# Two-wave mix-and-scan kernel: schedule of the turned-chunk evacuation on ScalarE and ordering of the shared statistics PSUM bank at the wave handover

A Trainium2 kernel in raw Bass, reviewed for correctness before it was run.

## The reference

~~~python
import numpy as np
import jax
import jax.numpy as jnp
def _softmax(x, axis=-1):
    return jax.nn.softmax(x, axis=axis)
def _gelu(x):
    return jax.nn.gelu(x, approximate=True)
def _silu(x):
    return jax.nn.silu(x)
def _sigmoid(x):
    return jax.nn.sigmoid(x)
def _layernorm(x, axis=-1, eps=1e-05):
    m = jnp.mean(x, axis=axis, keepdims=True)
    v = jnp.var(x, axis=axis, keepdims=True)
    return (x - m) / jnp.sqrt(v + eps)
def _scatter_add(tgt, idx, src, axis=0):
    return tgt.at[idx].add(src)
def _segment_sum(src, seg, n):
    return jax.ops.segment_sum(src, seg, n)
kernel_name = 'mk_conv_preact_d2_conv_nhwc128_r2_40e1d7'
def setup_inputs(seed: int=0):
    np.random.seed(seed)
    _w = jnp.asarray
    def _rec_inputs():
        import jax
        import jax.numpy as jnp
        _gk = jax.random.key(seed)
        x = -7.109e-05 + 0.9999 * jax.random.normal(jax.random.fold_in(_gk, 1), (16, 64, 128, 64), jnp.float32)
        return x
    x = _rec_inputs()
    def _L0_conv_setup():
        import jax, jax.numpy as jnp
        import numpy as np
        GAMMA = 4
        def _rel_indices(n):
            idx = jnp.arange(n, dtype=jnp.float32)
            d = idx[None, :] - idx[:, None]
            return jnp.stack([d, d * d], axis=-1)
        key = jax.random.key(seed)
        k1, k2, k3, k4 = jax.random.split(key, 4)
        b, w, n, c = (16, 64, 128, 64)
        x = jax.random.normal(k1, (b, w, n, c), dtype=jnp.float32)
        att_std = 0.01
        attention_centers = att_std * jax.random.normal(k2, (GAMMA, 1), dtype=jnp.float32)
        attention_spreads = 1.0 + att_std * jax.random.normal(k3, (GAMMA, 1), dtype=jnp.float32)
        token_proj_n_bias = 0.01 * jax.random.normal(k4, (1, n, 1), dtype=jnp.float32)
        return {'x': x, 'attention_centers': attention_centers, 'attention_spreads': attention_spreads, 'token_proj_n_bias': token_proj_n_bias}
    _L0_conv_all = _L0_conv_setup()
    _L0_conv_in = {k: v for k, v in _L0_conv_all.items() if k in ('attention_centers', 'attention_spreads', 'token_proj_n_bias')}
    del _L0_conv_all
    def _L1_conv_setup():
        import jax, jax.numpy as jnp
        import numpy as np
        B, H, W_DIM, C = (8, 64, 128, 64)
        K = 9
        def conv1d_same(y, W):
            return jax.lax.conv_general_dilated(y, W, window_strides=(1,), padding='SAME', dimension_numbers=('NWC', 'WIO', 'NWC'))
        key = jax.random.key(seed)
        kx, kw = jax.random.split(key)
        x = jax.random.normal(kx, (B, H, W_DIM, C), dtype=jnp.float32)
        W = jax.random.normal(kw, (K, C, C), dtype=jnp.float32) * 0.02
        return {'x': x, 'W': W}
    _L1_conv_all = _L1_conv_setup()
    _L1_conv_in = {k: v for k, v in _L1_conv_all.items() if k in ('W',)}
    del _L1_conv_all
    return {'x': x, 'L0_conv_attention_centers': _L0_conv_in['attention_centers'], 'L0_conv_attention_spreads': _L0_conv_in['attention_spreads'], 'L0_conv_token_proj_n_bias': _L0_conv_in['token_proj_n_bias'], 'L1_conv_W': _L1_conv_in['W']}
def reference(x, L0_conv_attention_centers, L0_conv_attention_spreads, L0_conv_token_proj_n_bias, L1_conv_W):
    import jax
    import jax.numpy as jnp
    def _L0_conv_ref(x, attention_centers, attention_spreads, token_proj_n_bias):
        import jax, jax.numpy as jnp
        import numpy as np
        GAMMA = 4
        def _rel_indices(n):
            idx = jnp.arange(n, dtype=jnp.float32)
            d = idx[None, :] - idx[:, None]
            return jnp.stack([d, d * d], axis=-1)
        b, w, n, c = x.shape
        s = attention_centers.shape[0]
        v = c // s
        pos_proj = -0.5 * jnp.concatenate([-2.0 * attention_centers * attention_spreads, attention_spreads], axis=-1)
        rel = _rel_indices(n)
        pos_score = jnp.einsum('mnd,sd->mns', rel, pos_proj)
        posmap = jax.nn.softmax(pos_score, axis=1)
        xr = x.reshape(b, w, n, v, s)
        out = jnp.einsum('mns,bwnvs->bwmvs', posmap, xr)
        out = out + token_proj_n_bias[None, :, :, :, None]
        return out.reshape(b, w, n, c)
    def _L1_conv_ref(x, W):
        import jax, jax.numpy as jnp
        import numpy as np
        B, H, W_DIM, C = (8, 64, 128, 64)
        K = 9
        def conv1d_same(y, W):
            return jax.lax.conv_general_dilated(y, W, window_strides=(1,), padding='SAME', dimension_numbers=('NWC', 'WIO', 'NWC'))
        rows = jnp.moveaxis(x, 1, 0)
        row0 = rows[0]
        def step(carry, row):
            new = row + jax.nn.relu(conv1d_same(carry, W))
            return (new, new)
        _, outs = jax.lax.scan(step, row0, rows[1:])
        out = jnp.concatenate([row0[None], outs], axis=0)
        return jnp.moveaxis(out, 0, 1)
    def _gn(v, G=32, eps=1e-05):
        B_, H_, W_, C_ = v.shape
        g = v.reshape(B_, H_, W_, G, C_ // G)
        m = jnp.mean(g, axis=(1, 2, 4), keepdims=True)
        s = jnp.var(g, axis=(1, 2, 4), keepdims=True)
        return ((g - m) / jnp.sqrt(s + eps)).reshape(v.shape)
    def _ln_c(v, eps=1e-06):
        m = jnp.mean(v, axis=-1, keepdims=True)
        s = jnp.var(v, axis=-1, keepdims=True)
        return (v - m) / jnp.sqrt(s + eps)
    def _ln_t(v, eps=1e-05):
        m = jnp.mean(v, axis=-1, keepdims=True)
        s = jnp.var(v, axis=-1, keepdims=True)
        return (v - m) / jnp.sqrt(s + eps)
    def _to_tokens(v):
        B_, H_, W_, C_ = v.shape
        return v.reshape(B_, H_ * W_, C_)
    def _from_tokens(t, like):
        return t.reshape(like.shape)
    x = x + _L0_conv_ref(_gn(x), L0_conv_attention_centers, L0_conv_attention_spreads, L0_conv_token_proj_n_bias)
    x = x + _L1_conv_ref(_gn(x), L1_conv_W)
    return x
_drawn_inputs = setup_inputs
def setup_inputs(seed=0):
    import zlib
    import numpy as np
    out = dict(_drawn_inputs(seed))
    spreads = {}
    factors = {'L0_conv_attention_centers': 8.0,
     'L0_conv_attention_spreads': 8.0,
     'L0_conv_token_proj_n_bias': 7.959}
    for name, (base, spread) in spreads.items():
        noise = np.random.default_rng([zlib.crc32(name.encode()), seed]).standard_normal(out[name].shape)
        drawn = base * np.exp(spread * noise) if base else spread * noise
        out[name] = jnp.asarray(drawn.astype(out[name].dtype))
    for name, factor in factors.items():
        out[name] = (out[name] * factor).astype(out[name].dtype)
    return out
~~~

## The kernel before

This version failed with a data race:

~~~text
PsumBankConflict: PSUM bank conflict (core 0): DVE READ(ps_small) and the earlier PE WRITE(ps_small) both use PSUM bank 7, partitions 0-31, and nothing orders them: the earlier instruction is PE instruction #718 and engine DVE is only synchronized with PE instructions through #701. Two engines may not access one 2048-byte PSUM bank within the same 32-partition quadrant at the same time, reads included and whether or not their bytes overlap (here partitions 0-127 on PE and 0-127 on DVE): the bank is one single-ported RAM per partition and the hardware does not arbitrate. On trn2 the NEFF runs to completion and NRT reports TRAINIUM_NC_ERROR_TYPE_PSUM_COLLISION (NRT_EXEC_COMPLETED_WITH_ERR, code 1004), a colliding read can return corrupted data and a colliding Activation or DVE write is mostly dropped; measured for every pairing of a PE write, an Activation read or write and a DVE read or write in one block, clean across quadrants and across banks. Order the two with a semaphore wait, or put them on different banks. (neuron-cc's scheduler fences such pairs, in a pass concourse does not run; Tile serializes the accesses to each PSUM bank.)
Prior Instruction I-4427 :  PE Matmult out=[dt.float32@ps_small_set:[[512, 128], [1, 32]]] in=[dt.float32@st1_set+97:[[192, 128], [3, 32]], dt.float32@inv256_set:[[128, 128], [1, 128]]] start_tensor_calc=False stop_tensor_calc=True tile_size=(128, 128) tile_position=(0, 0)  update:S[mean1_ps]++1
[cut]
~~~

~~~python
import concourse.bass as bass
from concourse import mybir
from contextlib import ExitStack
def mix_and_scan_kernel(nc: bass.Bass, x: bass.AP, centers: bass.AP, spreads: bass.AP,
                        token_bias: bass.AP, conv_w: bass.AP, out: bass.AP):
    f32 = mybir.dt.float32
    f32r = mybir.dt.float32r
    i32 = mybir.dt.int32
    ALU = mybir.AluOpType
    ACT = mybir.ActivationFunctionType
    AX = mybir.AxisListType
    B, H, N, C = x.shape
    S = centers.shape[0]
    V = C // S
    K = conv_w.shape[0]
    PAD = (K - 1) // 2
    P = 128
    J = N // 2
    G = 32
    CG = C // G
    EPS = 1e-5
    D = PAD + 1
    EDGE = PAD // 2
    W = B // 2
    NS = 2
    WS = W // NS
    SW = WS * J
    STEPS = 8
    ITERS = H // STEPS
    CH = 4
    CR = H // CH
    CC = CR * C
    HR = CR // 2
    RG = 4
    HALF_COUNT = H // 2 * CG
    x_nat = x.rearrange("b h (j q) c -> b q j h c", q=2)
    out_pairs = out.rearrange("b h (j q) c -> b h j (q c)", q=2)
    with ExitStack() as ctx:
        def sb(name, shape, dt=f32):
            return ctx.enter_context(nc.sbuf_tensor(name, shape, dt))
        def pb(name):
            return ctx.enter_context(nc.psum_tensor(name, [P, 512], f32))
        def sem(name):
            return ctx.enter_context(nc.semaphore(name))
        x1_paired = sb("x1_paired", [P, H * W * J])
        rows = sb("rows", [P, 2, RG, W, J])
        x_sb = sb("x_sb", [P, H * C])
        x_swap = sb("x_swap", [P, 2, HR, 2, C])
        xs = sb("xs", [P, CC])
        xh = sb("xh", [P, CC], f32r)
        xl = sb("xl", [P, CC], f32r)
        wh = sb("wh", [P, D, P], f32r)
        wl = sb("wl", [P, D, P], f32r)
        mix_h = sb("mix_h", [P, S, P], f32r)
        mix_l = sb("mix_l", [P, S, P], f32r)
        JP = J + 2 * EDGE
        carry_h = [sb(f"carry_h{s}", [P, WS, JP], f32r) for s in range(NS)]
        carry_l = [sb(f"carry_l{s}", [P, WS, JP], f32r) for s in range(NS)]
        carry = [sb(f"carry{s}", [P, SW]) for s in range(NS)]
        total = [sb(f"total{s}", [P, SW]) for s in range(NS)]
        staged = sb("staged", [P, 2, NS * SW])
        ident = sb("ident", [P, P])
        st1 = sb("st1", [P, 2, G, 3])
        dev = sb("dev", [P, 2, G])
        dev2 = sb("dev2", [P, 2, G])
        m2 = sb("m2", [P, 2, G])
        var1 = sb("var1", [P, G])
        rstd1 = sb("rstd1", [P, G])
        rstd1_c = sb("rstd1_c", [P, 2, G, CG])
        mean_rstd = sb("mean_rstd", [P, 2, G, CG])
        shift1 = sb("shift1", [P, 2])
        st2 = sb("st2", [P, 2 * CH, 6])
        mv = sb("mv", [P, 2])
        dev_c = sb("dev_c", [P, 1])
        var_p = sb("var_p", [P, 1])
        var2 = sb("var2", [P, 1])
        rstd2 = sb("rstd2", [P, B])
        shift2 = sb("shift2", [P, B])
        bias_col = sb("bias_col", [P, 1])
        half_power = sb("half_power", [P, G])
        inv256 = sb("inv256", [P, P])
        minus_avg = sb("minus_avg", [P, 1])
        group_avg = sb("group_avg", [P, 2, G, CG])
        w_raw = x1_paired[:, 0:D * P].rearrange("p (d m) -> p d m", d=D)
        at = D * P
        def scratch(n):
            nonlocal at
            at += n
            return x1_paired[:, at - n:at]
        dist = scratch(P)
        dist_i = scratch(P).bitcast(i32)
        dist2 = scratch(P)
        score = scratch(S * P).rearrange("p (s n) -> p s n", s=S)
        lin = scratch(S * P).rearrange("p (s n) -> p s n", s=S)
        prob = scratch(S * P).rearrange("p (s n) -> p s n", s=S)
        posmap = scratch(S * P).rearrange("p (s n) -> p s n", s=S)
        att_row = scratch(2 * S)
        proj_row = scratch(2 * S)
        proj = scratch(2 * S)
        neg_max = scratch(S)
        peak = scratch(S)
        exp_sum = scratch(S)
        inv_sum = scratch(S)
        ones_row = scratch(P)
        group_of = scratch(G)
        ps_conv = [pb(f"ps_conv{s}") for s in range(NS)]
        ps_mix = [pb(f"ps_mix{n}") for n in range(2)]
        ps_in = [pb(f"ps_in{n}") for n in range(2)]
        ps_out = pb("ps_out")
        ps_small = pb("ps_small")
        mean1 = ps_small[:, 0:G]
        var1_ps = ps_small[:, G:2 * G]
        shift1_ps = ps_small[:, 64:65]
        mean2 = ps_small[:, 66:67]
        var2_ps = ps_small[:, 68:69]
        w_loaded = sem("w_loaded")
        small_loaded = sem("small_loaded")
        w_zeroed = sem("w_zeroed")
        w_high = sem("w_high")
        setup_dve = sem("setup_dve")
        consts = sem("consts")
        pool_chain = sem("pool_chain")
        pool_consts = sem("pool_consts")
        proj_ps = sem("proj_ps")
        score_ready = sem("score_ready")
        prob_ready = sem("prob_ready")
        posmap_ready = sem("posmap_ready")
        posmap_t = sem("posmap_t")
        mix_high = sem("mix_high")
        setup_done = sem("setup_done")
        x_loaded = [sem(f"x_loaded{c}") for c in range(CH)]
        swapped = [sem(f"swapped{c}") for c in range(CH)]
        stats1_done = sem("stats1_done")
        mean1_ps = sem("mean1_ps")
        dev_ready = sem("dev_ready")
        dev2_ready = sem("dev2_ready")
        m2_ready = sem("m2_ready")
        var1_in_ps = sem("var1_in_ps")
        var1_ready = sem("var1_ready")
        rstd1_ready = sem("rstd1_ready")
        rstd1_c_ready = sem("rstd1_c_ready")
        mean_rstd_ready = sem("mean_rstd_ready")
        shift1_in_ps = sem("shift1_in_ps")
        shift1_ready = sem("shift1_ready")
        xs_ready = sem("xs_ready")
        xh_ready = sem("xh_ready")
        xl_ready = sem("xl_ready")
        mix_done = [sem(f"mix_done{n}") for n in range(2)]
        x1_done = [sem(f"x1_done{n}") for n in range(2)]
        in_turned = sem("in_turned")
        in_kept = sem("in_kept")
        stats2_done = sem("stats2_done")
        mv_ready = sem("mv_ready")
        mean2_ps = sem("mean2_ps")
        dev_c_ready = sem("dev_c_ready")
        var_p_ready = sem("var_p_ready")
        var2_in_ps = sem("var2_in_ps")
        var2_ready = sem("var2_ready")
        rstd2_ready = sem("rstd2_ready")
        shift2_ready = sem("shift2_ready")
        rows_ready = sem("rows_ready")
        conv_done = [sem(f"conv_done{s}") for s in range(NS)]
        carry_ready = [sem(f"carry_ready{s}") for s in range(NS)]
        high_ready = [sem(f"high_ready{s}") for s in range(NS)]
        low_ready = [sem(f"low_ready{s}") for s in range(NS)]
        total_ready = [sem(f"total_ready{s}") for s in range(NS)]
        out_turned = sem("out_turned")
        out_staged = sem("out_staged")
        stored = [sem(f"stored{n}") for n in range(2)]
        def x1_chunk_half(wave, b, c, u):
            if wave == 1:
                v = x1_paired[:, bass.ds(b * (H * J) + c * CR * J, CR * J)]
                v = v.rearrange("p (r h j) -> p h r j", r=2, j=J)
                return v[:, RG * u:RG * u + RG, :, :]
            v = x1_paired[:, :].rearrange("p (h w j) -> p h w j", w=W, j=J)
            v = v[:, c * CR:(c + 1) * CR, bass.ds(b, 1), :]
            v = v.rearrange("p (r h) w j -> p h r (w j)", r=2)
            return v[:, RG * u:RG * u + RG, :, :]
        def x1_rows(wave, it, row, n, b0, nb):
            if wave == 0:
                v = x1_paired[:, bass.ds(it * (STEPS * W * J) + row * W * J, n * W * J)]
                return v.rearrange("p (h w j) -> p h w j", h=n, w=W)[:, :, b0:b0 + nb, :]
            v = x1_paired[:, :].rearrange("p (w h j) -> p h w j", w=W, j=J)
            return v[:, bass.ds(it * STEPS + row, n), b0:b0 + nb, :]
        def alone(eng, done):
            eng.wait_ge(done, 1)
        def held(eng, n):
            return n if isinstance(n, int) else eng.to_reg(n)
        def is_zero(n):
            return isinstance(n, int) and n == 0
        def is_last(it):
            return isinstance(it, int) and it == ITERS - 1
        block = ctx.enter_context(nc.Block())
        @block.sync
        def _(sp):
            def load_chunk(b, c):
                for q in range(2):
                    src = x_nat[bass.ds(b, 1), q, :, c * CR:(c + 1) * CR, :]
                    sp.dma_start(x_sb[q * J:(q + 1) * J, c * CC:(c + 1) * CC].rearrange("j (h c) -> j h c", c=C),
                                 src.rearrange("b j h c -> (b j) h c")).then_inc(x_loaded[c], 16)
            def swap_chunk(b, c):
                n = b * CH + c
                mixed, turned = held(sp, n + 1), held(sp, 2 * (n - 1))
                alone(sp, w_zeroed)
                for m in range(2):
                    sp.wait_ge(x1_done[m], mixed)
                if not (isinstance(b, int) and n < 2):
                    sp.wait_ge(in_turned, turned)
                for q in range(2):
                    for r in range(2):
                        src = x_sb[q * J:(q + 1) * J, c * CC + r * HR * C:c * CC + (r + 1) * HR * C]
                        sp.dma_start(x_swap[r * J:(r + 1) * J, c % 2, :, q, :],
                                     src.rearrange("j (h c) -> j h c", c=C)).then_inc(swapped[c], 16)
            def batch(b, more):
                for c in range(CH):
                    swap_chunk(b, c)
                    if more:
                        copied = held(sp, (b + 1) * 64)
                        alone(sp, w_zeroed)
                        sp.wait_ge(swapped[c], copied)
                        load_chunk(b + 1, c)
            for c in range(CH):
                load_chunk(0, c)
            sp.wait_ge(w_zeroed, 1)
            for q in range(2):
                for o in range(2):
                    ds = [d for d in range(D) if 0 <= 2 * d + q - o < K]
                    k0 = 2 * ds[0] + q - o
                    sp.dma_start(w_raw[q * C:(q + 1) * C, ds[0]:ds[-1] + 1, o * C:(o + 1) * C],
                                 conv_w[k0:k0 + 2 * len(ds) - 1:2, :, :].rearrange("k c o -> c k o")
                                 ).then_inc(w_loaded, 16)
            batch(0, True)
            with sp.Fori(1, W) as b:
                batch(b, True)
            batch(W, True)
            with sp.Fori(W + 1, B - 1) as b:
                batch(b, True)
            batch(B - 1, False)
        @block.gpsimd
        def _(pool):
            nc.gpsimd.memset(ident[:, :], 0.0).then_inc(pool_chain, 1)
            nc.gpsimd.memset(group_of, 0.0).then_inc(pool_chain, 1)
            pool.wait_ge(pool_chain, 2)
            nc.gpsimd.affine_select(out=ident[:, :], in_=ident[:, :], compare_op=ALU.not_equal, fill=1.0,
                                    base=0, pattern=[[-1, P]], channel_multiplier=1).then_inc(pool_consts, 1)
            n = 2
            for q in range(2):
                for e in range(CG):
                    nc.gpsimd.affine_select(out=group_of, in_=group_of, compare_op=ALU.not_equal,
                                            fill=1.0 / (2 * CG), base=-(q * C + e), pattern=[[-CG, G]],
                                            channel_multiplier=1).then_inc(pool_chain, 1)
                    n += 1
                    pool.wait_ge(pool_chain, n)
            for q in range(2):
                for e in range(CG):
                    nc.gpsimd.tensor_copy(group_avg[:, q, :, e], group_of).then_inc(pool_consts, 1)
            nc.gpsimd.iota(dist_i, pattern=[[1, 2], [2, J]], base=0,
                           channel_multiplier=-1).then_inc(pool_consts, 1)
            def rstd1_of(b):
                pool.wait_ge(var1_ready, b + 1)
                if not is_zero(b):
                    pool.wait_ge(mean_rstd_ready, b)
                nc.gpsimd.tensor_tensor(rstd1[:, :], var1[:, :], half_power[:, :], ALU.pow).then_inc(rstd1_ready, 1)
                alone(pool, consts)
                pool.wait_ge(rstd1_ready, b + 1)
                for q in range(2):
                    nc.gpsimd.tensor_copy(rstd1_c[:, q, :, :],
                                          rstd1[:, :].unsqueeze(2).to_broadcast([P, G, CG])
                                          ).then_inc(rstd1_c_ready, 1)
                pool.wait_ge(rstd1_c_ready, 2 * b + 2)
            def scale_chunk(b, c):
                src = x_sb[:, c * CC:(c + 1) * CC].rearrange("p (h c) -> p h c", c=C)
                r = rstd1_c[:, 0, :, :].rearrange("p g e -> p (g e)").unsqueeze(1).to_broadcast([P, CR, C])
                nc.gpsimd.tensor_tensor(xs[:, :].rearrange("p (h c) -> p h c", c=C), src, r,
                                        ALU.mult).then_inc(xs_ready, 1)
            def low_chunk(b, c):
                n = b * CH + c
                pool.wait_ge(xh_ready, n + 1)
                if not is_zero(n):
                    for m in range(2):
                        pool.wait_ge(mix_done[m], n)
                nc.gpsimd.tensor_tensor(xl[:, :], xs[:, :], xh[:, :].bitcast(f32), ALU.subtract).then_inc(xl_ready, 1)
                pool.wait_ge(xl_ready, n + 1)
            def rstd2_of(b):
                pool.wait_ge(var2_ready, b + 1)
                nc.gpsimd.tensor_tensor(rstd2[:, bass.ds(b, 1)], var2[:, :], half_power[:, 0:1],
                                        ALU.pow).then_inc(rstd2_ready, 1)
            def prep(b, i, prev):
                if i == 0:
                    rstd1_of(b)
                if 1 <= i <= CH:
                    low_chunk(b, i - 1)
                if i < CH:
                    scale_chunk(b, i)
                if i == 3 and prev:
                    rstd2_of(b - 1)
            def add_carry(wave, it, i, s):
                t = (it + wave * ITERS) * STEPS + i
                pool.wait_ge(carry_ready[s], t + 1)
                if not is_zero(t):
                    pool.wait_ge(out_turned, t)
                nc.gpsimd.tensor_tensor(total[s][:, :].rearrange("p (w j) -> p w j", w=WS),
                                        x1_rows(wave, it, i, 1, s * WS, WS)[:, 0, :, :],
                                        carry[s][:, :].rearrange("p (w j) -> p w j", w=WS),
                                        ALU.add).then_inc(total_ready[s], 1)
            def iteration(wave, it, b, prev):
                for i in range(STEPS):
                    for s in range(NS):
                        add_carry(wave, it, i, s)
                    if b is not None:
                        prep(b, i, prev)
            pool.wait_ge(consts, 1)
            for i in range(STEPS):
                prep(0, i, False)
            with pool.Fori(1, W) as b:
                for i in range(STEPS):
                    prep(b, i, True)
            rstd2_of(W - 1)
            iteration(0, 0, W, False)
            with pool.Fori(1, ITERS - 1) as it:
                iteration(0, it, it + W, True)
            iteration(0, ITERS - 1, B - 1, True)
            rstd2_of(B - 1)
            with pool.Fori(0, ITERS) as it:
                iteration(1, it, None, False)
        @block.scalar
        def _(act):
            act.dma_start(att_row[0:1, 0:S], centers.rearrange("s a -> a s")).then_inc(small_loaded, 16)
            act.dma_start(att_row[0:1, S:2 * S], spreads.rearrange("s a -> a s")).then_inc(small_loaded, 16)
            for q in range(2):
                act.dma_start(bias_col[q * J:(q + 1) * J, :],
                              token_bias.rearrange("a (j q) e -> q j (a e)", q=2)[q, :, :],
                              allow_slow_non_contiguous=True).then_inc(small_loaded, 16)
            for s in range(S):
                act.wait_ge(score_ready, s + 1)
                nc.scalar.activation(prob[:, s, :], score[:, s, :], ACT.Exp, bias=neg_max[:, s:s + 1],
                                     accum_out=exp_sum[:, s:s + 1]).then_inc(prob_ready, 1)
            def high_chunk(b, c):
                n = b * CH + c
                act.wait_ge(xs_ready, n + 1)
                if not is_zero(n):
                    for m in range(2):
                        act.wait_ge(mix_done[m], n)
                nc.scalar.activation(xh[:, :], xs[:, :], ACT.Copy).then_inc(xh_ready, 1)
            def keep_in(b, wave, bw, c, free):
                n = b * CH + c
                act.wait_ge(shift1_ready, b + 1)
                if free is not None:
                    for s in range(NS):
                        act.wait_ge(total_ready[s], free)
                for u in range(2):
                    half = held(act, 2 * n + u + 1)
                    alone(act, setup_done)
                    act.wait_ge(in_turned, half)
                    nc.scalar.activation(x1_chunk_half(wave, bw, c, u),
                                         ps_in[u][:, :].rearrange("p (h r j) -> p h r j", h=RG, r=2),
                                         ACT.Identity, bias=shift1[:, 0:1]).then_inc(in_kept, 1)
            def prep(b, wave, bw, i, prev, it):
                def over(steps):
                    return None if it is None else it * STEPS + steps
                if i == 0 and prev:
                    keep_in(b - 1, wave, bw - 1, 3, over(0))
                if 1 <= i <= CH:
                    high_chunk(b, i - 1)
                if i >= CH + 1:
                    keep_in(b, wave, bw, i - CH - 1, over(2 * (i - CH)))
            def norm_rows(wave, it, g, w):
                t = (it + wave * ITERS) * STEPS + g * RG
                if not (isinstance(t, int) and t < 2 * RG):
                    used = held(act, t - RG)
                    alone(act, setup_done)
                    for s in range(NS):
                        act.wait_ge(carry_ready[s], used)
                b = wave * W + w
                nc.scalar.activation(rows[:, g, :, w, :], x1_rows(wave, it, g * RG, RG, w, 1)[:, :, 0, :],
                                     ACT.Identity, scale=rstd2[:, b:b + 1],
                                     bias=shift2[:, b:b + 1]).then_inc(rows_ready, 1)
            def stage_out(t, buf):
                act.wait_ge(out_turned, t)
                if not (isinstance(t, int) and t <= 2):
                    act.wait_ge(stored[buf], (t - 1 - buf) * 16)
                nc.scalar.activation(staged[:, buf, :], ps_out[:, :], ACT.Copy).then_inc(out_staged, 1)
            def store_row(wave, h, t, buf):
                act.wait_ge(out_staged, t)
                src = staged[:, buf, :].rearrange("p (m f) -> p m f", f=P)
                for e in range(2):
                    dst = out_pairs[wave * W + e:(wave + 1) * W:2, bass.ds(h, 1), :, :]
                    act.dma_start(dst.rearrange("m h j f -> (h j) m f"),
                                  src[e * J:(e + 1) * J, :, :]).then_inc(stored[buf], 16)
            def iteration(wave, it, b, prev):
                first, last = is_zero(it), is_last(it)
                for i in range(STEPS):
                    t = (it + wave * ITERS) * STEPS + i
                    begins = first and i == 0
                    for s in range(NS):
                        if not (last and i == STEPS - 1):
                            act.wait_ge(carry_ready[s], t + 1)
                            nc.scalar.activation(carry_h[s][:, :, EDGE:EDGE + J],
                                                 carry[s][:, :].rearrange("p (w j) -> p w j", w=WS),
                                                 ACT.Copy).then_inc(high_ready[s], 1)
                        if s == 0 and not begins:
                            stage_out(t, (i + 1) % 2)
                        if s == 1 and not begins:
                            store_row(wave, it * STEPS + i - 1, t, (i + 1) % 2)
                        if not (last and i >= RG):
                            norm_rows(wave, it + i // RG, 1 - i // RG, (i % RG) * NS + s)
                    if b is not None:
                        prep(b, 1, it, i, prev, it)
            act.wait_ge(setup_done, 1)
            for i in range(STEPS):
                prep(0, 0, 0, i, False, None)
            with act.Fori(1, W) as b:
                for i in range(STEPS):
                    prep(b, 0, b, i, True, None)
            keep_in(W - 1, 0, W - 1, 3, None)
            act.wait_ge(shift2_ready, W)
            for w in range(W):
                norm_rows(0, 0, 0, w)
            iteration(0, 0, W, False)
            with act.Fori(1, ITERS - 1) as it:
                iteration(0, it, it + W, True)
            iteration(0, ITERS - 1, B - 1, True)
            keep_in(B - 1, 1, W - 1, 3, H)
            stage_out(H, 1)
            store_row(0, H - 1, H, 1)
            act.wait_ge(shift2_ready, B)
            for w in range(W):
                norm_rows(1, 0, 0, w)
            iteration(1, 0, None, False)
            with act.Fori(1, ITERS - 1) as it:
                iteration(1, it, None, False)
            iteration(1, ITERS - 1, None, False)
            stage_out(2 * H, 1)
            store_row(1, H - 1, 2 * H, 1)
            for n in range(2):
                act.wait_ge(stored[n], 2 * H // 2 * 32)
        @block.vector
        def _(dve):
            nc.vector.memset(w_raw, 0.0).then_inc(w_zeroed, 1)
            nc.vector.memset(half_power[:, :], -0.5).then_inc(consts, 1)
            nc.vector.memset(ones_row, 1.0)
            nc.vector.memset(inv256[:, :], 1.0 / (2 * P))
            nc.vector.memset(minus_avg[:, :], -1.0 / P)
            for s in range(NS):
                nc.vector.memset(carry_h[s][:, :, :].bitcast(f32), 0.0).then_inc(high_ready[s], 1)
                nc.vector.memset(carry_l[s][:, :, :].bitcast(f32), 0.0).then_inc(low_ready[s], 1)
            def stats1(b, half, first, count):
                for c in (2 * half, 2 * half + 1):
                    dve.wait_ge(x_loaded[c], 32 * (b + 1))
                v = x_sb[:, 2 * half * CC:2 * (half + 1) * CC]
                v = v.rearrange("p (h m g e) -> p m h e g", m=G // 2, g=2, e=CG)
                for m in range(first, first + count):
                    ins = nc.vector.bn_stats(st1[:, half, 2 * m:2 * m + 2, :].rearrange("p g k -> p (g k)"),
                                             v[:, m, :, :, :])
                if half == 1 and first + count == G // 2:
                    ins.then_inc(stats1_done, 1)
            for half in range(2):
                stats1(0, half, 0, G // 2)
            dve.wait_ge(small_loaded, 64)
            dve.wait_ge(pool_consts, 2 + 2 * CG)
            nc.vector.tensor_tensor(proj_row[0:1, 0:S], att_row[0:1, 0:S], att_row[0:1, S:2 * S], ALU.mult)
            nc.vector.tensor_scalar(proj_row[0:1, S:2 * S], att_row[0:1, S:2 * S], -0.5, None,
                                    ALU.mult).then_inc(setup_dve, 1)
            nc.vector.tensor_copy(dist, dist_i).then_inc(setup_dve, 1)
            dve.wait_ge(setup_dve, 2)
            nc.vector.tensor_tensor(dist2, dist, dist, ALU.mult).then_inc(setup_dve, 1)
            dve.wait_ge(proj_ps, 1)
            nc.vector.tensor_copy(proj, ps_small[:, 0:2 * S]).then_inc(setup_dve, 1)
            dve.wait_ge(setup_dve, 4)
            for s in range(S):
                nc.vector.tensor_scalar(lin[:, s, :], dist, proj[:, s:s + 1], None, ALU.mult).then_inc(setup_dve, 1)
            dve.wait_ge(setup_dve, 4 + S)
            for s in range(S):
                nc.vector.scalar_tensor_tensor(score[:, s, :], dist2, proj[:, S + s:S + s + 1], lin[:, s, :],
                                               ALU.mult, ALU.add).then_inc(setup_dve, 1)
            dve.wait_ge(setup_dve, 4 + 2 * S)
            nc.vector.reduce_max(peak, score, AX.X).then_inc(setup_dve, 1)
            dve.wait_ge(setup_dve, 5 + 2 * S)
            nc.vector.tensor_scalar(neg_max, peak, -1.0, None, ALU.mult).then_inc(score_ready, S)
            dve.wait_ge(prob_ready, S)
            nc.vector.reciprocal(inv_sum, exp_sum).then_inc(setup_dve, 1)
            dve.wait_ge(setup_dve, 6 + 2 * S)
            for s in range(S):
                nc.vector.tensor_scalar(posmap[:, s, :], prob[:, s, :], inv_sum[:, s:s + 1], None,
                                        ALU.mult).then_inc(posmap_ready, 1)
            dve.wait_ge(w_loaded, 64)
            nc.vector.tensor_copy(wh[:, :, :], w_raw).then_inc(w_high, 1)
            dve.wait_ge(w_high, 1)
            nc.vector.tensor_tensor(wl[:, :, :], w_raw, wh[:, :, :].bitcast(f32), ALU.subtract)
            dve.wait_ge(posmap_t, 1)
            turned = ps_in[0][:, :].rearrange("p (s j q) -> p s q j", s=S, q=2)
            for s in range(S):
                nc.vector.tensor_copy(mix_h[:, s, :].rearrange("p (q j) -> p q j", q=2), turned[:, s, :, :]
                                      ).then_inc(mix_high, 1)
            dve.wait_ge(mix_high, S)
            for s in range(S):
                ins = nc.vector.tensor_tensor(mix_l[:, s, :].rearrange("p (q j) -> p q j", q=2), turned[:, s, :, :],
                                              mix_h[:, s, :].bitcast(f32).rearrange("p (q j) -> p q j", q=2),
                                              ALU.subtract)
            ins.then_inc(setup_done, 1)
            def spread(row):
                return row.unsqueeze(1).unsqueeze(3).to_broadcast([P, 2, G, CG])
            def deviations1(b):
                dve.wait_ge(mean1_ps, b + 1)
                nc.vector.tensor_tensor(dev[:, :, :], st1[:, :, :, 1],
                                        mean1.unsqueeze(1).to_broadcast([P, 2, G]),
                                        ALU.subtract).then_inc(dev_ready, 1)
                dve.wait_ge(dev_ready, b + 1)
                nc.vector.tensor_tensor(dev2[:, :, :], dev[:, :, :], dev[:, :, :], ALU.mult).then_inc(dev2_ready, 1)
                dve.wait_ge(dev2_ready, b + 1)
                nc.vector.scalar_tensor_tensor(m2[:, :, :], dev2[:, :, :], float(HALF_COUNT), st1[:, :, :, 2],
                                               ALU.mult, ALU.add).then_inc(m2_ready, 1)
            def variance1(b):
                dve.wait_ge(var1_in_ps, b + 1)
                nc.vector.tensor_scalar(var1[:, :], var1_ps, 1.0 / HALF_COUNT, EPS, ALU.mult,
                                        ALU.add).then_inc(var1_ready, 1)
            def mean_rstd1(b):
                dve.wait_ge(rstd1_c_ready, 2 * b + 2)
                nc.vector.tensor_tensor(mean_rstd[:, :, :, :], spread(mean1), rstd1_c[:, :, :, :],
                                        ALU.mult).then_inc(mean_rstd_ready, 1)
            def keep_shift1(b):
                dve.wait_ge(shift1_in_ps, b + 1)
                if not is_zero(b):
                    dve.wait_ge(in_kept, 2 * CH * b)
                nc.vector.tensor_copy(shift1[:, 0:1], shift1_ps).then_inc(shift1_ready, 1)
            def mix_to_x1(b, c, m):
                dve.wait_ge(mix_done[m], b * CH + c + 1)
                for s in (2 * m, 2 * m + 1):
                    v = x_sb[:, c * CC + s:(c + 1) * CC:S]
                    ins = nc.vector.scalar_tensor_tensor(v, ps_mix[m][:, (s % 2) * CR * V:(s % 2 + 1) * CR * V],
                                                         bias_col[:, 0:1], v, ALU.add, ALU.add)
                ins.then_inc(x1_done[m], 1)
            def stats2(b, wave, bw, c, u):
                dve.wait_ge(in_kept, 2 * (b * CH + c) + u + 1)
                nc.vector.bn_stats(st2[:, 2 * c + u, :], x1_chunk_half(wave, bw, c, u)).then_inc(stats2_done, 1)
            def moments2(b):
                alone(dve, consts)
                dve.wait_ge(stats2_done, 2 * CH * (b + 1))
                nc.vector.bn_aggr(mv[:, :], st2[:, :, :].rearrange("p n k -> p (n k)")).then_inc(mv_ready, 1)
            def deviations2(b):
                dve.wait_ge(mean2_ps, b + 1)
                nc.vector.tensor_tensor(dev_c[:, :], mv[:, 0:1], mean2, ALU.subtract).then_inc(dev_c_ready, 1)
                dve.wait_ge(dev_c_ready, b + 1)
                nc.vector.scalar_tensor_tensor(var_p[:, :], dev_c[:, :], dev_c[:, 0:1], mv[:, 1:2],
                                               ALU.mult, ALU.add).then_inc(var_p_ready, 1)
            def variance2(b):
                dve.wait_ge(var2_in_ps, b + 1)
                nc.vector.tensor_scalar(var2[:, :], var2_ps, EPS, None, ALU.add).then_inc(var2_ready, 1)
            def shift2_of(b):
                dve.wait_ge(rstd2_ready, b + 1)
                nc.vector.scalar_tensor_tensor(shift2[:, bass.ds(b, 1)], mean2, -1.0, rstd2[:, bass.ds(b, 1)],
                                               ALU.mult, ALU.mult).then_inc(shift2_ready, 1)
            def prep(b, wave, bw, i, gap, prev, more):
                if i == 0 and gap == 1:
                    deviations1(b)
                if i == 0 and gap >= 2 and prev:
                    stats2(b - 1, wave, bw - 1, 2, gap - 2)
                if i == 0 and gap == 3:
                    variance1(b)
                if i == 1 and gap == 1:
                    mean_rstd1(b)
                if i == 1 and gap >= 2 and prev:
                    stats2(b - 1, wave, bw - 1, 3, gap - 2)
                if i == 1 and gap == 3:
                    keep_shift1(b)
                    if prev:
                        moments2(b - 1)
                if i == 2 and prev:
                    if gap == 1:
                        deviations2(b - 1)
                    if gap == 3:
                        variance2(b - 1)
                if 3 <= i < 3 + CH and gap in (0, 2):
                    mix_to_x1(b, i - 3, gap // 2)
                if i == 3 and gap == 3 and prev:
                    shift2_of(b - 1)
                if i in (6, 7) and gap in (1, 3):
                    stats2(b, wave, bw, i - 6, gap // 2)
                if i in (6, 7) and more:
                    stats1(b + 1, i - 6, G // 8 * gap, G // 8)
            def finish(b, wave, bw):
                for c in (2, 3):
                    for u in range(2):
                        stats2(b, wave, bw, c, u)
                moments2(b)
                deviations2(b)
                variance2(b)
                shift2_of(b)
            def iteration(wave, it, b, prev, more):
                last = is_last(it)
                for i in range(STEPS):
                    t = (it + wave * ITERS) * STEPS + i
                    for s in range(NS):
                        dve.wait_ge(conv_done[s], t + 1)
                        if i % RG == 0:
                            dve.wait_ge(rows_ready, 2 * t + W)
                        if not is_zero(t):
                            dve.wait_ge(total_ready[s], t)
                        nc.vector.scalar_tensor_tensor(
                            carry[s][:, :], ps_conv[s][:, 0:SW], 0.0,
                            rows[:, i // RG, i % RG, s * WS:(s + 1) * WS, :].rearrange("p w j -> p (w j)"),
                            ALU.max, ALU.add).then_inc(carry_ready[s], 1)
                        if b is not None:
                            prep(b, 1, it, i, 2 * s, prev, more)
                        if not (last and i == STEPS - 1):
                            dve.wait_ge(high_ready[s], t + 2)
                            nc.vector.tensor_tensor(carry_l[s][:, :, EDGE:EDGE + J],
                                                    carry[s][:, :].rearrange("p (w j) -> p w j", w=WS),
                                                    carry_h[s][:, :, EDGE:EDGE + J].bitcast(f32),
                                                    ALU.subtract).then_inc(low_ready[s], 1)
                        if b is not None:
                            prep(b, 1, it, i, 2 * s + 1, prev, more)
            for i in range(STEPS):
                for gap in range(4):
                    prep(0, 0, 0, i, gap, False, True)
            with dve.Fori(1, W) as b:
                for i in range(STEPS):
                    for gap in range(4):
                        prep(b, 0, b, i, gap, True, True)
            finish(W - 1, 0, W - 1)
            iteration(0, 0, W, False, True)
            with dve.Fori(1, ITERS - 1) as it:
                iteration(0, it, it + W, True, True)
            iteration(0, ITERS - 1, B - 1, True, False)
            for s in range(NS):
                nc.vector.memset(carry_h[s][:, :, :].bitcast(f32), 0.0).then_inc(high_ready[s], 1)
                nc.vector.memset(carry_l[s][:, :, :].bitcast(f32), 0.0).then_inc(low_ready[s], 1)
            finish(B - 1, 1, W - 1)
            with dve.Fori(0, ITERS - 1) as it:
                iteration(1, it, None, False, False)
            iteration(1, ITERS - 1, None, False, False)
        @block.tensor
        def _(pe):
            pe.wait_ge(setup_dve, 1)
            nc.tensor.matmul(ps_small[:, 0:2 * S], ones_row[0:1, :], proj_row[0:1, :],
                             start=True, stop=True).then_inc(proj_ps, 1)
            pe.wait_ge(posmap_ready, S)
            pe.wait_ge(pool_consts, 1)
            for s in range(S):
                ins = nc.tensor.transpose(ps_in[0][:, s * P:(s + 1) * P], posmap[:, s, :], ident[:, :])
            ins.then_inc(posmap_t, 1)
            pe.wait_ge(setup_done, 1)
            def average(ps, weights, srcs, done):
                for n, v in enumerate(srcs):
                    ins = nc.tensor.matmul(ps, weights, v, start=(n == 0), stop=(n == len(srcs) - 1))
                ins.then_inc(done, 1)
            def mix_chunk(b, c):
                n = b * CH + c
                pe.wait_ge(xl_ready, n + 1)
                for m in range(2):
                    if not is_zero(n):
                        pe.wait_ge(x1_done[m], n)
                    for s in (2 * m, 2 * m + 1):
                        ps = ps_mix[m][:, (s % 2) * CR * V:(s % 2 + 1) * CR * V]
                        nc.tensor.matmul(ps, mix_h[:, s, :], xh[:, s:CC:S], start=True, stop=False)
                        nc.tensor.matmul(ps, mix_h[:, s, :], xl[:, s:CC:S], start=False, stop=False)
                        ins = nc.tensor.matmul(ps, mix_l[:, s, :], xh[:, s:CC:S], start=False, stop=True)
                    ins.then_inc(mix_done[m], 1)
            def turn_in(b, c):
                n = b * CH + c
                pe.wait_ge(swapped[c], 64 * (b + 1))
                for u in range(2):
                    if not is_zero(n):
                        pe.wait_ge(in_kept, 2 * n - 1 + u)
                    for h in range(RG):
                        ins = nc.tensor.transpose(ps_in[u][:, h * P:(h + 1) * P],
                                                  x_swap[:, c % 2, RG * u + h, :, :].rearrange("p q c -> p (q c)"), ident[:, :])
                    ins.then_inc(in_turned, 1)
            def prep(b, i, after, prev):
                if i == 0 and after == 0:
                    pe.wait_ge(stats1_done, b + 1)
                    average(mean1, inv256[:, :], [st1[:, half, :, 1] for half in range(2)], mean1_ps)
                    if prev:
                        turn_in(b - 1, 3)
                if i == 0 and after == 1:
                    pe.wait_ge(m2_ready, b + 1)
                    average(var1_ps, inv256[:, :], [m2[:, half, :] for half in range(2)], var1_in_ps)
                if i == 1 and after == 1:
                    pe.wait_ge(mean_rstd_ready, b + 1)
                    average(shift1_ps, mean_rstd[:, :, :, :].rearrange("p q g e -> p (q g e)"),
                            [minus_avg[:, :]], shift1_in_ps)
                if i == 2 and prev:
                    if after == 0:
                        pe.wait_ge(mv_ready, b)
                        average(mean2, group_avg[:, :, :, :].rearrange("p q g e -> p (q g e)"),
                                [mv[:, 0:1]], mean2_ps)
                    else:
                        pe.wait_ge(var_p_ready, b)
                        average(var2_ps, group_avg[:, :, :, :].rearrange("p q g e -> p (q g e)"),
                                [var_p[:, :]], var2_in_ps)
                if 2 <= i < 2 + CH and after == 1:
                    mix_chunk(b, i - 2)
                if i in (4, 5, 7) and after == 0:
                    turn_in(b, {4: 0, 5: 1, 7: 2}[i])
            def finish(b):
                turn_in(b, 3)
                pe.wait_ge(mv_ready, b + 1)
                average(mean2, group_avg[:, :, :, :].rearrange("p q g e -> p (q g e)"), [mv[:, 0:1]], mean2_ps)
                pe.wait_ge(var_p_ready, b + 1)
                average(var2_ps, group_avg[:, :, :, :].rearrange("p q g e -> p (q g e)"), [var_p[:, :]], var2_in_ps)
            def turn_out(t):
                if not (isinstance(t, int) and t <= 1):
                    pe.wait_ge(out_staged, t - 1)
                for s in range(NS):
                    pe.wait_ge(total_ready[s], t)
                    for m in range(WS // 2):
                        ins = nc.tensor.transpose(ps_out[:, s * SW + m * P:s * SW + (m + 1) * P],
                                                  total[s][:, m * P:(m + 1) * P], ident[:, :])
                ins.then_inc(out_turned, 1)
            def convolve(t, s):
                pe.wait_ge(high_ready[s], t + 1)
                for w in (wh, wl):
                    for d in range(D):
                        nc.tensor.matmul(ps_conv[s][:, 0:SW], w[:, d, :], carry_h[s][:, :, d:d + J],
                                         start=(w is wh and d == 0), stop=False)
                pe.wait_ge(low_ready[s], t + 1)
                for d in range(D):
                    ins = nc.tensor.matmul(ps_conv[s][:, 0:SW], wh[:, d, :], carry_l[s][:, :, d:d + J],
                                           start=False, stop=(d == D - 1))
                ins.then_inc(conv_done[s], 1)
            def iteration(wave, it, b, prev):
                for i in range(STEPS):
                    t = (it + wave * ITERS) * STEPS + i
                    for s in range(NS):
                        convolve(t, s)
                        if s == 0 and not (i == 0 and is_zero(it)):
                            turn_out(t)
                        if b is not None:
                            prep(b, i, s, prev)
            for i in range(STEPS):
                for s in range(2):
                    prep(0, i, s, False)
            with pe.Fori(1, W) as b:
                for i in range(STEPS):
                    for s in range(2):
                        prep(b, i, s, True)
            finish(W - 1)
            iteration(0, 0, W, False)
            with pe.Fori(1, ITERS - 1) as it:
                iteration(0, it, it + W, True)
            iteration(0, ITERS - 1, B - 1, True)
            turn_out(H)
            finish(B - 1)
            iteration(1, 0, None, False)
            with pe.Fori(1, ITERS) as it:
                iteration(1, it, None, False)
            turn_out(2 * H)
_INS = ['x', 'L0_conv_attention_centers', 'L0_conv_attention_spreads', 'L0_conv_token_proj_n_bias', 'L1_conv_W']
_OUTS = [((16, 64, 128, 64), 'float32')]
def kernel(**inputs):
    import numpy as _np
    import concourse.bacc as _bacc
    from concourse import mybir as _mybir
    from concourse.bass_utils import run_bass_kernel_spmd as _run
    nc = _bacc.Bacc("TRN2", target_bir_lowering=False, num_devices=1)
    arrays, args = {}, []
    for name in _INS:
        a = _np.ascontiguousarray(inputs[name])
        arrays[f"in_{name}_dram"] = a
        args.append(nc.dram_tensor(f"in_{name}_dram", a.shape, _mybir.dt.from_np(a.dtype), kind="ExternalInput").ap())
    for i, (shape, dtype) in enumerate(_OUTS):
        dt = _mybir.dt.from_np(_np.dtype(dtype))
        args.append(nc.dram_tensor(f"out_{i}_dram", shape, dt, kind="ExternalOutput").ap())
    mix_and_scan_kernel(nc, *args)
    r = _run(nc, [arrays], core_ids=[0])
    return r.results[0]["out_0_dram"]
~~~

## The change

The kernel group-normalises and position-mixes sixteen batches, then runs a row scan with a 9-tap convolution in two waves of eight. Preparation of the second wave's batches is woven between the scan steps of the first wave. This revision puts one table, `TURN_STEP`, behind both the PE transposes and the ScalarE evacuations, so each turned chunk is evacuated in the step that turns it. It also makes PE hold the first statistics matmul of the second wave until VectorE has finished the previous batch's second normalisation.

~~~diff
--- before.py
+++ after.py
@@ -31,8 +31,9 @@
     CR = H // CH
     CC = CR * C
     HR = CR // 2
     RG = 4
+    TURN_STEP = {4: 0, 5: 1, 7: 2}
     HALF_COUNT = H // 2 * CG
     x_nat = x.rearrange("b h (j q) c -> b q j h c", q=2)
     out_pairs = out.rearrange("b h (j q) c -> b h j (q c)", q=2)
     with ExitStack() as ctx:
@@ -361,10 +362,11 @@
                 if i == 0 and prev:
                     keep_in(b - 1, wave, bw - 1, 3, over(0))
                 if 1 <= i <= CH:
                     high_chunk(b, i - 1)
-                if i >= CH + 1:
-                    keep_in(b, wave, bw, i - CH - 1, over(2 * (i - CH)))
+                if i in TURN_STEP:
+                    c = TURN_STEP[i]
+                    keep_in(b, wave, bw, c, over(2 * (c + 1)))
             def norm_rows(wave, it, g, w):
                 t = (it + wave * ITERS) * STEPS + g * RG
                 if not (isinstance(t, int) and t < 2 * RG):
                     used = held(act, t - RG)
@@ -668,8 +670,10 @@
                     ins.then_inc(in_turned, 1)
             def prep(b, i, after, prev):
                 if i == 0 and after == 0:
                     pe.wait_ge(stats1_done, b + 1)
+                    if not prev and not is_zero(b):
+                        pe.wait_ge(shift2_ready, b)
                     average(mean1, inv256[:, :], [st1[:, half, :, 1] for half in range(2)], mean1_ps)
                     if prev:
                         turn_in(b - 1, 3)
                 if i == 0 and after == 1:
@@ -689,10 +693,10 @@
                         average(var2_ps, group_avg[:, :, :, :].rearrange("p q g e -> p (q g e)"),
                                 [var_p[:, :]], var2_in_ps)
                 if 2 <= i < 2 + CH and after == 1:
                     mix_chunk(b, i - 2)
-                if i in (4, 5, 7) and after == 0:
-                    turn_in(b, {4: 0, 5: 1, 7: 2}[i])
+                if i in TURN_STEP and after == 0:
+                    turn_in(b, TURN_STEP[i])
             def finish(b):
                 turn_in(b, 3)
                 pe.wait_ge(mv_ready, b + 1)
                 average(mean2, group_avg[:, :, :, :].rearrange("p q g e -> p (q g e)"), [mv[:, 0:1]], mean2_ps)
~~~

## The check

The check is the build for the chip, then a run in the instruction-level simulator with its race detector on. The run must end, and the outputs must be finite and agree with the reference within bounds. The ways it can end:

A. it passes
B. a data race: two accesses to the same memory (SBUF, PSUM or DRAM) that nothing orders, a PSUM bank conflict among them
C. a semaphore race: a wait that different increments can meet, or an increment or clear that is not ordered with a wait and can change what the wait sees
D. deadlock or hang: instructions wait on each other for ever, whether the build finds the cycle, the simulator stops, or the run times out
E. NaN or inf turns up in an output or on the way
F. wrong values: finite, but they differ from the reference by more than the check allows
G. a read of memory that was never written or still holds another tile's data, or an access out of bounds
H. the build refuses the kernel: no space, an operand or instruction that the hardware rules do not allow, or a check of the builder such as low-precision accumulation
I. the chip stops the program with an error

## The review, before the run

**The reported conflict (`ps_small`).** PE issues 5 setup instructions, 77 for batch 0, 7×87 in the loop and 10 in `finish(W - 1)`, which is 701. `convolve(0, 0)` adds 15 and the two `mean1` matmuls reach #718. So the racing pair was `mean1` of batch 8 against VectorE's `variance2`/`shift2_of` in `finish(W - 1)`. The new `pe.wait_ge(shift2_ready, b)` with b = 8 needs the eighth `shift2_of`, the last read of that bank. It fires only there: batch 0 is zero and every other call has `prev` true. VectorE runs `finish` before its first scan iteration, and Pool runs `rstd2_of(W - 1)` before its own. The wait therefore closes no cycle.

**Other `ps_small` pairs.**
- `mean1(b)` waits for `stats1_done`, signalled at step 7 gap 3, after `shift2_of` at step 3.
- `var1` waits for `m2_ready`, and `shift1` for `mean_rstd_ready`.
- `mean2` waits for `mv_ready`, which follows `keep_shift1`.
- `var2` waits for `var_p_ready`.
- `finish(B - 1)` has the same guards.

**Evacuation schedule, the riskiest area.** PE's `turn_in(b, 1)` at step 5 runs before `convolve(t, 1)` and waits for chunk 0 in `in_kept`. With the old ScalarE position at the end of step 5, ScalarE first needed `carry_ready[1]` of step 5, which was a cycle inside a scan iteration. Now chunk 0 is kept at the end of step 4, chunk 1 at step 5 and chunk 2 at step 7. Chunk 3 stays at the next step 0.

At step 4 ScalarE first runs `high_chunk(b, 3)`, which needs `mix_done` ≥ 4b+3. That is `mix_chunk(b, 2)` at PE step 4 after stream 1. It needs `x1_done` ≥ 4b+2, from VectorE step 4 gap 2, after `conv_done[1]` of step 4. All of these precede PE step 5. Chunk 2 at step 7 needs chunk 1 kept at step 5. VectorE reads chunk 0 at step 6, chunk 1 at step 7 and chunks 2 and 3 at the next steps 0 and 1, always later.

**Reuse of `x1_paired`.** Wave-1 chunk c of batch `it` lands on wave-0 rows 8·it+2c and 8·it+2c+1. `over(2 * (c + 1))` demands `total_ready` ≥ 8·it+2c+2, exactly those rows consumed, with values unchanged by the edit. ScalarE's `norm_rows` reads them earlier, and the chain `rows_ready`, `carry_ready`, `total_ready` puts that read before the overwrite.

**Other buffers.**
- `ps_in`: `in_kept` ≥ 2n−1+u before PE rewrites it, and `in_turned` ≥ 2n+u+1 before ScalarE reads it.
- `x_swap`: `in_turned` ≥ 2(n−1) frees the buffer used two chunks back.
- `x_sb`: reload follows `swapped[c]`, which follows `x1_done`.
- `ps_mix`: `x1_done[m]` and `mix_done[m]` pair up.
- `ps_conv`: `high_ready` ≥ t+1 follows VectorE's previous read.
- `ps_out`, `total`: `out_staged`, `out_turned` and `total_ready` pair up.
- `rows`: slot reuse waits for `carry_ready` ≥ t−4, and the read needs 2t+8.

**Semaphore counts.** `high_ready` reaches 1+63 in wave 0, and the memset makes 65, which is what step 64 needs. `low_ready` is the same. The two incrementing engines of `high_ready` are separated by `conv_done`/`carry_ready`. `stored[buf]` waits match 32 per row, ending at 64·32 = 2048. `stage_out(H, 1)` needs 992, from 31 stores.

**Layouts and numerics.** The tap index k = 2d+q−o matches the even/odd pairing. Zero carry makes step 0 yield the normalised row 0. Softmax rows sum to one, so the mean shift may be added after mixing. Three high/low products keep fp32r error small. Start flags open no second group in a live accumulation bank.

**Least trust.** The interleaved iterations are the weakest place, above all `turn_in` between the two convolutions. The failed run reached only their first step, so later scan steps are covered here by tracing alone. No cycle or unordered pair was found.

Chances: A 80%, B 6%, C 2%, D 6%, E 0.5%, F 4%, G 0.5%, H 0.5%, I 0.5%.

Forecast: A.

## The result

The version passed the check.

## Why

**The reported bank conflict.** The earlier run stopped at PE #718 on `ps_small`, with VectorE ordered only through #701. PE issues 5 instructions in setup, 77 for batch 0, 7×87 for batches 1 to 7, and 10 in `finish(W - 1)`, which makes 701. `convolve(0, 0)` adds 15 and the two `mean1` matmuls of batch 8 are #717 and #718. #701 is the `var2_ps` matmul of batch 7, so the unordered reads are `variance2` or `shift2_of` in VectorE's `finish(W - 1, 0, W - 1)`.

Nothing else held PE back there. `stats1_done` for batch 8 is signalled before VectorE enters `finish`, and `convolve(0, 0)` needs only memset increments that come still earlier. Inside the loops the same wait suffices, because `shift2_of` runs at step 3 and `stats1` signals at step 7 on the same engine.

The new line is `pe.wait_ge(shift2_ready, b)` with b = 8. Seven increments come from the loop and the eighth from `finish`. `shift2_of` is the bank's last reader, and it waits on `rstd2_ready`, which itself follows `var2_ready`. So `variance2` is covered too. It is the only changed line that orders this pair.

Small slips would have broken it:
- Waiting on `var2_ready` would leave the `mean2` read in `shift2_of` unordered.
- Waiting for `b + 1` would hang: the ninth increment is batch 8's, in the next iteration, which PE must reach first.
- Dropping `not prev` would hang: at step 0 of batch b only b−1 increments exist, and the next needs `mean2`, which PE writes at step 2.

None of these was run.

**The evacuation schedule.** In PE code order at step 5, `turn_in(b, 1)` stands between `convolve(t, 0)` and `convolve(t, 1)`. In ScalarE code order, `prep` stands after the waits on `carry_ready[1]` of that step. With the old condition `if i >= CH + 1:`, chunk 0 was kept in step 5's `prep`. PE at `turn_in(b, 1)` would have waited for `in_kept`, ScalarE for `carry_ready[1]`, and VectorE for `conv_done[1]`, which PE had yet to issue. By tracing this is a cycle. The earlier run stopped at step 0 of the first iteration, so it never reached that place.

Now `if i in TURN_STEP:` keeps chunk 0 in step 4. From PE's step 4 ScalarE needs `mix_done` and `in_turned` there; `xs_ready`, `shift1_ready` and `total_ready` come from steps no later than that. It needs nothing from PE's step 5. Chunk 1 is kept in step 5 before PE turns chunk 2 in step 7, and VectorE's `stats2` reads each chunk later.

**Overwriting `x1_paired`.** A wave-1 chunk covers two wave-0 rows. `over(2 * (c + 1))` asks for exactly the same count per chunk as before, so moving the call earlier cannot let a write pass Pool's read.

**What is not settled.** The pass covers both edits together. No run shows the wait without the new schedule, so the old cycle rests on the trace. The earlier run's message, which is cut as printed, also does not tell which of the two VectorE reads raised the report.

## On a chip

The Trainium skill's page "PSUM — Partial Sum Buffer" says the hardware does not arbitrate a bank collision but finishes with status 1004 and possibly wrong data, so the pass settles this order only as far as the simulator models semaphores and completion as the chip does. Whether GpSimd's `ALU.pow` and the fp32r high and low splits give the same accuracy on silicon rests on nothing shown.

## The review in hindsight

The forecast was right. Two steps decided it. The first was the count to #701 and #718, which tied the message to batch 7's second normalisation and batch 8's `mean1`, and so showed that `shift2_ready` ≥ 8 is the right wait.

The second was looking beyond the reported race. It found that the old ScalarE position at step 5 formed a cycle with `turn_in(b, 1)`, in a part the failed run never reached, and that the new table removes it. It then checked step 4's own needs, `mix_done` and `x1_done`, to see that the move made no new cycle.

The 6% kept for a deadlock was fair, since those later scan steps had not been run before. No real flaw is seen.

## What to carry to other kernels

When a loop's tail work is peeled into a separate `finish`, a wait that implied "all readers of this bank are done" inside the loop may no longer imply it at the handover. List each engine's last access to each PSUM bank there, and check that the next engine to write the bank waits, directly or through a chain, for every one of them. A run that stops at an early race says nothing of later steps, so trace them for cycles before trusting a fix. When one engine produces in the middle of a step and another frees the buffer at the end of that step, check that the next producer does not sit ahead of what the freeing engine still waits for.
